# A change to a kernel

A Trainium2 kernel in Tile for eight cores. Each change is traced through the code before it is run; then its result is given, and at the end why.

## The inputs

From the reference program:

~~~python
kernel_name = 'mk_adaln_d1_jaxref_r8_c24b73'
~~~

The reference program's inputs, by name, type and shape, before any split over the cores:

~~~text
L0_attn_x: bfloat16 [4, 512, 256]
L0_attn_wq: bfloat16 [256, 256]
L0_attn_wk: bfloat16 [256, 256]
L0_attn_wv: bfloat16 [256, 256]
L0_attn_wo: bfloat16 [256, 256]
L0_ffn_gate_w: bfloat16 [32, 256]
L0_ffn_gate_up_proj: bfloat16 [32, 192, 256]
L0_ffn_down_proj: bfloat16 [32, 256, 96]
L0_ffn_shared_gate_w: bfloat16 [512, 256]
L0_ffn_shared_up_w: bfloat16 [512, 256]
L0_ffn_shared_down_w: bfloat16 [256, 512]
L0_ffn_shared_expert_gate_w: bfloat16 [1, 256]
L0_c: bfloat16 [4, 256]
L0_wmod: bfloat16 [256, 1536]
~~~

## The kernel

This version passes the check below.

~~~python
import concourse.bass as bass
import concourse.tile as tile
from concourse import mybir
from concourse.masks import make_identity
AF = mybir.ActivationFunctionType
ALU = mybir.AluOpType
AX = mybir.AxisListType
ET = mybir.EngineType
BF = mybir.dt.bfloat16
F32 = mybir.dt.float32
I32 = mybir.dt.int32
HEADROOM = 80.0
MAX_SPREAD = 148.0
FLAG_BITS = 0x3F7D70A4
EARLY = 3
GROUPS = [list(range(8))]
SIDES = ("left", "right")
def input_shard_spec():
    allc = ("core_a", "core_b", "hbm")
    return {
        "L0_attn_x": (("core_a", "core_b"), None, None),
        "L0_c": (("core_a", "core_b"), None),
        "L0_ffn_gate_up_proj": (allc, None, None),
        "L0_ffn_down_proj": (allc, None, None),
        "L0_ffn_shared_gate_w": (allc, None),
        "L0_ffn_shared_up_w": (allc, None),
        "L0_ffn_shared_down_w": (None, allc),
    }
def kernel(tc, ins, outs):
    nc = tc.nc
    x = ins["L0_attn_x"]
    wq, wk, wv, wo = (ins["L0_attn_w" + s] for s in "qkvo")
    gw = ins["L0_ffn_gate_w"]
    gu = ins["L0_ffn_gate_up_proj"]
    dn = ins["L0_ffn_down_proj"]
    sgw, suw, sdw = ins["L0_ffn_shared_gate_w"], ins["L0_ffn_shared_up_w"], ins["L0_ffn_shared_down_w"]
    segw = ins["L0_ffn_shared_expert_gate_w"]
    cin, wmod = ins["L0_c"], ins["L0_wmod"]
    out = outs[0]
    import contextlib
    with contextlib.ExitStack() as st:
        man = contextlib.ExitStack()
        man.enter_context(tc.manual_schedule(engines={ET.PE, ET.Activation, ET.DVE, ET.Pool}))
        cp = st.enter_context(tc.tile_pool(name="const", bufs=1))
        wp = st.enter_context(tc.tile_pool(name="work", bufs=2))
        pa = st.enter_context(tc.tile_pool(name="pacc", bufs=2, space=bass.MemoryType.PSUM))
        pt = st.enter_context(tc.tile_pool(name="ptp", bufs=2, space=bass.MemoryType.PSUM))
        pbx = [contextlib.ExitStack() for _ in range(2)]
        pbs = [pbx[i].enter_context(tc.tile_pool(name=f"pbig{i}", bufs=1, space=bass.MemoryType.PSUM, side=SIDES[i])) for i in range(2)]
        pms = [None, None]
        def to_moe(i):
            pbx[i].close()
            pms[i] = st.enter_context(tc.tile_pool(name=f"pmoe{i}", bufs=2, space=bass.MemoryType.PSUM, side=SIDES[i]))
        def big(i):
            return pbs[i % 2].tile([128, 1024], F32, name="big", tag="big")
        def acc():
            return pa.tile([128, 512], F32, name="acc", tag="acc")
        def tp(shape, dt):
            return pt.tile(shape, dt, name="tp", tag="tp")
        x_sb = cp.tile([128, 4, 256], BF, name="x_sb")
        xv = x[0].rearrange("(t p) d -> p t d", p=128)
        nc.sync.dma_start(out=x_sb[:, 0:2], in_=xv[:, 0:2])
        nc.scalar.dma_start(out=x_sb[:, 2:4], in_=xv[:, 2:4])
        w_sb = {nm: cp.tile([128, 2, 256], BF, name="w_sb_" + nm) for nm in "kqvo"}
        def wload(eng, nm, w):
            eng.dma_start(out=w_sb[nm][:], in_=w.rearrange("(b p) i -> p b i", p=128))
        cT = cp.tile([128, 2], BF, name="cT")
        nc.scalar.dma_start(out=cT[:], in_=cin[0].rearrange("(k p) -> p k", p=128))
        wload(nc.sync, "k", wk)
        wload(nc.scalar, "q", wq)
        wm = cp.tile([128, 2, 1536], BF, name="wm")
        wmv = wmod.rearrange("(k p) j -> p k j", p=128)
        gu_sb = cp.tile([128, 6, 256], BF, name="gu_sb")
        nc.sync.dma_start(out=wm[:, :, 0:512], in_=wmv[:, :, 0:512])
        nc.sync.dma_start(out=gu_sb[:], in_=gu.rearrange("e n d -> (e n) d").rearrange("(j p) d -> p j d", p=128))
        wload(nc.sync, "v", wv)
        dn_sb = cp.tile([128, 4, 2, 96], BF, name="dn_sb")
        nc.sync.dma_start(out=dn_sb[:].rearrange("p e b f -> p (e b) f"),
                          in_=dn.rearrange("e n d -> (e n) d").rearrange("(j p) d -> p j d", p=128))
        nc.sync.dma_start(out=wm[:, :, 512:1536], in_=wmv[:, :, 512:1536])
        sh_sb = cp.tile([128, 256], BF, name="sh_sb")
        nc.sync.dma_start(out=sh_sb[0:64], in_=sgw[:, :])
        nc.sync.dma_start(out=sh_sb[64:128], in_=suw[:, :])
        sd_sb = cp.tile([128, 2, 64], BF, name="sd_sb")
        nc.sync.dma_start(out=sd_sb[:], in_=sdw.rearrange("(b p) f -> p b f", p=128))
        gw_sb = cp.tile([33, 256], BF, name="gw_sb")
        nc.sync.dma_start(out=gw_sb[0:32], in_=gw[:, :])
        nc.sync.dma_start(out=gw_sb[32:33], in_=segw[:, :])
        wload(nc.sync, "o", wo)
        pid_sp = nc.sync.partition_id()
        own_sp = pid_sp % 2
        x_own = cp.tile([128, 2, 256], BF, name="x_own")
        nc.sync.dma_start(out=x_own[:], in_=x[0, bass.ds(own_sp * 256, 256), :].rearrange("(t p) d -> p t d", p=128))
        own_pe = nc.tensor.partition_id() % 2
        own_off = own_pe * 256
        wz = cp.tile([128, 512], BF, name="wz")
        ws = cp.tile([128, 1], F32, name="ws")
        wqT = cp.tile([128, 2, 16, 32], BF, name="wqT")
        wkT = cp.tile([128, 2, 16, 32], BF, name="wkT")
        identf = cp.tile([128, 128], F32, name="identf")
        ident = cp.tile([128, 128], BF, name="ident")
        mhalf = cp.tile([128, 4], F32, name="mhalf")
        ones16 = cp.tile([128, 1], F32, name="ones16")
        head = cp.tile([128, 1], F32, name="head")
        hmask = cp.tile([128, 4, 32], BF, name="hmask")
        bones = cp.tile([128, 80], F32, name="bones")
        bo4 = cp.tile([128, 4], F32, name="bo4")
        vaug = cp.tile([128, 4, 16, 17], BF, name="vaug")
        sel = cp.tile([128, 9, 128], BF, name="sel")
        modB = cp.tile([128, 6], F32, name="modB")
        gb = cp.tile([128, 256], F32, name="gb")
        gbr = cp.tile([128, 256], F32, name="gbr")
        gbm = cp.tile([128, 256], F32, name="gbm")
        gbn = cp.tile([128, 256], F32, name="gbn")
        screp = cp.tile([128, 2, 128], BF, name="screp")
        woT = cp.tile([128, 2, 256], BF, name="woT")
        gwf = cp.tile([128, 256], BF, name="gwf")
        cbs = [cp.tile([128, 128], BF, name=f"cb{t}") for t in range(2)]
        sdd = cp.tile([128, 2, 2, 64], BF, name="sdd")
        gwT = cp.tile([128, 2, 33], BF, name="gwT")
        gs_sb = cp.tile([128, 4, 4, 128], BF, name="gs_sb")
        ds_sb = cp.tile([128, 4, 256], BF, name="ds_sb")
        mv = cp.tile([128, 4, 2], F32, name="mv")
        h_tok = cp.tile([128, 4, 256], BF, name="h_tok")
        rstd = cp.tile([128, 4], F32, name="rstd")
        vcp, acp, gcp = nc.vector.tensor_copy, nc.scalar.copy, nc.gpsimd.tensor_copy
        def warm(n, cols=512):
            p = pt.tile([128, 512], F32, name="tp", tag="tp")
            for _ in range(n):
                nc.tensor.matmul(p[:, 0:cols], wz[:, 0:128], wz[:, 0:cols], start=True, stop=True)
        nc.vector.memset(wz[:], 0.0)
        nc.scalar.activation(ws[:], wz[:, 0:1], AF.Tanh)
        make_identity(nc, identf[:])
        nc.gpsimd.memset(mhalf[:], -0.5)
        nc.gpsimd.memset(bones[:], 0.0)
        nc.gpsimd.memset(hmask[:], 0.0)
        warm(6)
        nc.vector.memset(wkT[:], 0.0)
        nc.vector.memset(wqT[:], 0.0)
        qM = cp.tile([128, 2, 4, 4, 128], BF, name="qM")
        nc.gpsimd.memset(qM[:, 0, 2:4], 0.0)
        nc.gpsimd.memset(qM[:, 1], 0.0)
        bst = [cp.tile([128, 6], F32, name=f"bst{i}") for i in range(4)]
        def bn(i):
            nc.vector.bn_stats(bst[i][:], x_sb[:, i, :])
        def aggr(i):
            nc.vector.bn_aggr(mv[:, i, :], bst[i][:])
        def rs(i):
            nc.vector.tensor_scalar(rstd[:, i:i + 2], mv[:, i:i + 2, 1], 1e-5, None, op0=ALU.add)
            nc.gpsimd.tensor_tensor(rstd[:, i:i + 2], rstd[:, i:i + 2], mhalf[:, 0:2], op=ALU.pow)
        def norm(i):
            nc.vector.tensor_scalar(h_tok[:, i, :], x_sb[:, i, :], mv[:, i, 0:1], rstd[:, i:i + 1],
                                    op0=ALU.subtract, op1=ALU.mult)
        def wtr(nm, alloc=None):
            p = (alloc or tp)([128, 2, 256], BF)
            for k in range(2):
                for b in range(2):
                    nc.tensor.transpose(p[:, k, b * 128:(b + 1) * 128], w_sb[nm][:, b, k * 128:(k + 1) * 128], ident[:])
            return p
        def wev(p, dst, padded, engs):
            for k in range(2):
                if padded:
                    engs[k](dst[:, k, :, 0:16], p[:, k, :].rearrange("p (h d) -> p h d", d=16))
                else:
                    engs[k](dst[:, k, :], p[:, k, :])
        vcp(ident[:], identf[:])
        bn(0)
        bn(1)
        aggr(0)
        bn(2)
        aggr(1)
        rs(0)
        bn(3)
        aggr(2)
        aggr(3)
        rs(2)
        nc.vector.tensor_reduce(ones16[:], identf[:, 16:128:32], axis=AX.X, op=ALU.add)
        nc.vector.tensor_reduce(bo4[:], identf[:].rearrange("p (g r) -> p g r", g=4)[:, :, 0:16], axis=AX.X, op=ALU.add)
        nc.vector.tensor_scalar(head[:], ones16[:], HEADROOM, None, op0=ALU.mult)
        hc = cp.tile([128, 2], F32, name="hc")
        nc.vector.tensor_scalar(hc[:], cT[:], 0.5, None, op0=ALU.mult)
        thc = cp.tile([128, 2], F32, name="thc")
        nc.scalar.activation(thc[:], cT[:], AF.Tanh, scale=0.5)
        norm(0)
        norm(1)
        sc = cp.tile([128, 2], BF, name="sc")
        nc.vector.scalar_tensor_tensor(sc[:], thc[:], 1.0, hc[:], op0=ALU.add, op1=ALU.mult)
        wev(wtr("k"), wkT, True, (acp, acp))
        wev(wtr("q"), wqT, True, (acp, acp))
        norm(2)
        norm(3)
        modA = cp.tile([128, 4], F32, name="modA")
        pmA = tp([128, 4], F32)
        for q in range(2):
            for b in range(2):
                for k in range(2):
                    nc.tensor.matmul(pmA[:, 2 * q + b:2 * q + b + 1], wm[:, k, q * 256 + b * 128:q * 256 + b * 128 + 128],
                                     sc[:, k:k + 1], start=k == 0, stop=k == 1)
        vcp(modA[:, 0:2], pmA[:, 0:2])
        nc.vector.tensor_scalar(modA[:, 2:4], pmA[:, 2:4], 1.0, None, op0=ALU.add)
        vcp(hmask[:, :, 16], bo4[:])
        vcp(bones[:].rearrange("p (b r) -> p b r", r=20)[:, :, 0:4], bo4[:].unsqueeze(1).to_broadcast([128, 4, 4]))
        mine = [cp.tile([128, 3, 2, 128], BF, name=f"mine{k}") for k in range(2)]
        mine_d = cp.tile([128, 768], BF, name="mine_d")
        mine_s = cp.tile([128, 512], BF, name="mine_s")
        every = [cp.tile([128, 8, 768], BF, name=f"every{k}") for k in range(2)]
        every_d = cp.tile([128, 8, 768], BF, name="every_d")
        every_s = cp.tile([128, 8, 512], BF, name="every_s")
        def gutr(k):
            p = tp([128, 768], BF)[:] if k else pa.tile([128, 1024], BF, name="acc", tag="acc")[:, 0:768]
            for j in range(6):
                nc.tensor.transpose(p[:, j * 128:(j + 1) * 128], gu_sb[:, j, k * 128:(k + 1) * 128], ident[:])
            return p.rearrange("p (e g f c) -> p g f e c", e=4, g=2, f=3)
        def guev(p, k, g, cpy):
            cpy(mine[k][:, :, g, :].rearrange("p f (e c) -> p f e c", e=4), p[:, g])
        def spread(f, dst, src):
            with tc.collective(replica_groups=GROUPS, shared_outs=[dst[:]], sems=1, stream="w%d" % f) as cc:
                (recv,) = cc.sems
                inc = cc.remote_dma_broadcast_einops(dst[:], src, remote_sem=recv, repeat="R p f -> S p R f")
                cc.wait_inc(recv, inc, acquire=[dst[:]])
        hT = cp.tile([128, 2, 512], BF, name="hT")
        hb = [pbs[i].tile([128, 2048], BF, name="big", tag="big") for i in range(2)]
        hp = [hb[k][:, 0:512] for k in range(2)]
        def htr(i):
            for k in range(2):
                nc.tensor.transpose(hp[k][:, i * 128:(i + 1) * 128], h_tok[:, i, k * 128:(k + 1) * 128], ident[:])
        wvT = cp.tile([128, 2, 256], BF, name="wvT")
        dcp = cp.tile([128, 2, 3, 4, 32], BF, name="dcp")
        for i in range(4):
            htr(i)
        nc.vector.tensor_scalar(hT[:, 0, :], hp[0], modA[:, 2:3], modA[:, 0:1], op0=ALU.mult, op1=ALU.add)
        nc.scalar.activation(hT[:, 1, :], hp[1], AF.Identity, scale=modA[:, 3:4], bias=modA[:, 1:2])
        hold = {}
        pmS = cp.tile([128, 6], F32, name="pmS")
        def mod_a(qi):
            misc, q = hold["misc"], (3, 4, 2)[qi]
            for b in range(2):
                for k in range(2):
                    nc.tensor.matmul(misc[:, 2 * qi + b:2 * qi + b + 1], wm[:, k, q * 256 + b * 128:q * 256 + b * 128 + 128],
                                     sc[:, k:k + 1], start=k == 0, stop=k == 1)
        def mod_ev():
            vcp(pmS[:], hold["misc"][:, 0:6])
        def gwt_pe():
            for k in range(2):
                nc.tensor.matmul(hold["misc"][:, 64 + 33 * k:97 + 33 * k], gwf[:, k * 128:(k + 1) * 128], ident[:, 0:33], start=True, stop=True)
        def gwt_dve():
            vcp(gwT[:].rearrange("p k e -> p (k e)"), hold["misc"][:, 64:130])
        def gb_pe():
            p = hold["gb"] = acc()[:, 0:256]
            for k in range(2):
                nc.tensor.matmul(p, screp[:, k, :], wm[:, k, 1280:1536], start=k == 0, stop=k == 1)
        def gb_act():
            acp(gbr[:], hold["gb"])
        def mod_dve():
            sg = cp.tile([128, 2], F32, name="sga")
            mg = cp.tile([128, 2], F32, name="mga")
            src = pmS[:, 4:6]
            nc.vector.tensor_scalar(sg[:], src, 0.0, 2.0, op0=ALU.is_ge, op1=ALU.mult)
            nc.vector.tensor_scalar(mg[:], src, 0.25, None, op0=ALU.max)
            vcp(modB[:, 0:2], pmS[:, 0:2])
            nc.vector.scalar_tensor_tensor(mg[:], src, -1.0, mg[:], op0=ALU.mult, op1=ALU.max)
            nc.vector.tensor_scalar(modB[:, 2:4], pmS[:, 2:4], 1.0, None, op0=ALU.add)
            nc.vector.scalar_tensor_tensor(modB[:, 4:6], sg[:], -1.0, mg[:], op0=ALU.add, op1=ALU.mult)
            for b in range(2):
                nc.vector.tensor_scalar(w_sb["o"][:, b, :], w_sb["o"][:, b, :], modB[:, 4 + b:5 + b], None, op0=ALU.mult)
        nc.gpsimd.memset(vaug[:, :, :, 16:17], 1.0)
        kT = cp.tile([128, 4, 512], BF, name="kT")
        qT = cp.tile([128, 4, 256], BF, name="qT")
        kab = cp.tile([128, 4], F32, name="kab")
        ksum = cp.tile([128, 4], F32, name="ksum")
        qab = cp.tile([128, 4, 256], BF, name="qab")
        ubd = cp.tile([128, 4, 128], BF, name="ubd")
        def kproj(b, p):
            for k in range(2):
                nc.tensor.matmul(p, wkT[:, k, 4 * b:4 * b + 4, :].rearrange("p h d -> p (h d)"), hT[:, k, :], start=k == 0, stop=k == 1)
        def kevac(b, p, on_act):
            if on_act:
                nc.scalar.activation(kT[:, b, :], p, AF.Identity, bias=ones16[:], accum_out=ksum[:, b:b + 1])
            else:
                nc.vector.tensor_scalar(kT[:, b, :], p, ones16[:], 0.0, op0=ALU.add, op1=ALU.add, accum_out=ksum[:, b:b + 1])
        def kmax_r(b, eng=nc.vector):
            eng.tensor_reduce(kab[:, b:b + 1], kT[:, b, :], axis=AX.X, op=ALU.max, apply_absolute_value=True)
        def kmax_p(b, p):
            nc.vector.tensor_reduce(kab[:, b:b + 1], p, axis=AX.X, op=ALU.max, apply_absolute_value=True)
        def kmax_u(b):
            nc.vector.tensor_scalar(ubd[:, b, :], hmask[:].rearrange("p g r -> p (g r)"), kab[:, b:b + 1], -1.0, op0=ALU.mult, op1=ALU.mult)
        def kmax(b):
            kmax_r(b)
            kmax_u(b)
        pq = {}
        def qproj(b, slot):
            for k in range(2):
                nc.tensor.matmul(pq[b], wqT[:, k, 4 * b:4 * b + 4, :].rearrange("p h d -> p (h d)"),
                                 hT[:, k, bass.ds(own_off, 256)], start=slot == 0 and k == 0, stop=k == 1, skip_group_check=True)
        def qabs(b, src, n=1):
            nc.scalar.activation(qab[:, b:b + n, :].rearrange("p b q -> p (b q)"), src, AF.Abs)
        def bound(b):
            nc.tensor.matmul(pq[b], ubd[:, b, :], qab[:, b, :], start=False, stop=True, skip_group_check=True)
        def vproj(i2):
            p = tp([128, 2, 256], F32)
            for j in range(2):
                i = 2 * i2 + j
                for k in range(2):
                    nc.tensor.matmul(p[:, j, :], hT[:, k, i * 128:(i + 1) * 128], wvT[:, k, :], start=k == 0, stop=k == 1)
            return p
        def vevac(i2, p, cpy):
            cpy(vaug[:, 2 * i2:2 * i2 + 2, :, 0:16], p[:].rearrange("p t (h d) -> p t h d", d=16))
        units = [(t, b, gp) for t in range(2) for b in range(4) for gp in range(2)]
        sbuf = {}
        pv = {}
        def masked(u):
            return u >= 4
        def qmask(t, b, cpy=gcp, gs=range(4)):
            for g in gs:
                cpy(qM[32 * g:32 * g + 32, t, b, g, :], qT[32 * g:32 * g + 32, b, t * 128:(t + 1) * 128])
        def scores(u, s):
            t, b, gp = units[u]
            for kt in range(4):
                if masked(u):
                    nc.tensor.matmul(s[:, kt * 256:(kt + 1) * 256], kT[:, b, kt * 128:(kt + 1) * 128],
                                     qM[:, t, b, 2 * gp:2 * gp + 2, :].rearrange("p g q -> p (g q)"), start=True, stop=True)
                    continue
                for j in range(2):
                    g = 2 * gp + j
                    nc.tensor.matmul(s[:, j * 512 + kt * 128:j * 512 + (kt + 1) * 128],
                                     kT[32 * g:32 * g + 32, b, kt * 128:(kt + 1) * 128],
                                     qT[32 * g:32 * g + 32, b, t * 128:(t + 1) * 128], start=True, stop=True)
        def weigh(u, s, pr):
            nc.scalar.activation(pr[:], s[:], AF.Exp)
        def values(u, pr):
            t, b, gp = units[u]
            for j in range(2):
                h = 4 * b + 2 * gp + j
                for kt in range(4):
                    o = kt * 256 + j * 128 if masked(u) else j * 512 + kt * 128
                    nc.tensor.matmul(pv[t][:, h * 17:h * 17 + 17], pr[:, o:o + 128], vaug[:, kt, h, :], start=kt == 0, stop=kt == 3)
        prs = {}
        def expo(u):
            prs[u] = wp.tile([128, 1024], BF, name="pr", bufs=10)
            weigh(u, sbuf[u], prs[u])
        def snext(u, busy=0):
            sbuf[u] = big(u)
            if busy:
                nc.tensor.matmul(sbuf[u][:, 0:busy], wz[:, 0:128], wz[:, 0:busy], start=True, stop=True)
            scores(u, sbuf[u])
        def dum(t):
            if t not in pv:
                pv[t] = acc()
            for _ in range(2):
                nc.tensor.matmul(pv[t][:, 272:512], wz[:, 0:128], wz[:, 0:240], start=True, stop=True)
        def val(u):
            if units[u][0] not in pv:
                pv[units[u][0]] = acc()
            values(u, prs[u])
        def unit(u):
            expo(u)
            if u + 2 < len(units):
                snext(u + 2)
            val(u)
        def qevac(b, on_act=False):
            if on_act:
                nc.scalar.activation(qT[:, b, :], pq[b], AF.Identity, bias=head[:])
            else:
                nc.vector.tensor_scalar(qT[:, b, :], pq[b], head[:], None, op0=ALU.add)
        bonesv = bones[:, 0:64].rearrange("p (b h) -> p b h", h=16)
        kbd = cp.tile([128, 4, 128], BF, name="kbd")
        kmean = cp.tile([128, 4], F32, name="kmean")
        nmx = cp.tile([128, 1], F32, name="nmx")
        bnd = cp.tile([1, 1], F32, name="bnd")
        def check_a(part):
            if part == 0:
                nc.vector.tensor_scalar(kmean[:], ksum[:], 0.0, None, op0=ALU.max)
                nc.vector.scalar_tensor_tensor(kmean[:], ksum[:], -1.0, kmean[:], op0=ALU.mult, op1=ALU.max)
            else:
                nc.vector.scalar_tensor_tensor(kmean[:], kmean[:], 1.0 / 512.0, kab[:], op0=ALU.mult, op1=ALU.add)
                nc.vector.scalar_tensor_tensor(kbd[:, :, 0:16], bonesv, 1.0 / MAX_SPREAD, kmean[:].unsqueeze(2).to_broadcast([128, 4, 16]), op0=ALU.mult, op1=ALU.mult)
        def check_b():
            pc = hold["misc"]
            for b in range(4):
                nc.tensor.matmul(pc[:, 256:512], kbd[:, b], qab[:, b, :], start=b == 0, stop=b == 3)
        def check_m():
            nc.vector.tensor_reduce(nmx[:], hold["misc"][:, 256:512], axis=AX.X, op=ALU.max)
        def check_c():
            nc.tensor.matmul(hold["misc"][:, 16:32], nmx[:].to_broadcast([128, 128]), identf[:, 0:16], start=True, stop=True)
        def check_d():
            nc.vector.tensor_reduce(bnd[:], hold["misc"][0:1, 16:32], axis=AX.X, op=ALU.max)
        def rest_a_pe():
            pd = hold["pd"] = tp([128, 768], BF)
            for f in range(3):
                for b in range(2):
                    nc.tensor.transpose(pd[:, f * 256 + b * 128:f * 256 + (b + 1) * 128], dcp[:, b, f].rearrange("p e c -> p (e c)"), ident[:])
        def rest_a_dve():
            vcp(mine_d[:], hold["pd"][:])
        def rest_b_pe():
            ps = hold["ps"] = tp([128, 512], BF)
            for k in range(2):
                nc.tensor.transpose(ps[:, k * 128:(k + 1) * 128], sh_sb[:, k * 128:(k + 1) * 128], ident[:])
            for b in range(2):
                nc.tensor.transpose(ps[:, 256 + b * 128:256 + (b + 1) * 128], sdd[:, b].rearrange("p a f -> p (a f)"), ident[:])
        def rest_b_dve():
            vcp(mine_s[:], hold["ps"][:])
        def wo_pe():
            hold["wo"] = wtr("o")
        def wo_dve():
            wev(hold["wo"], woT, False, (vcp, vcp))
        def gate_b():
            nc.gpsimd.tensor_scalar(gbn[:], gbr[:], 0.0, -0.5, op0=ALU.is_ge, op1=ALU.add)
            nc.gpsimd.tensor_tensor(gbm[:], gbr[:], gbn[:], op=ALU.mult)
            nc.gpsimd.tensor_scalar(gbm[:], gbm[:], 0.125, 4.0, op0=ALU.max, op1=ALU.mult)
        def gate_c():
            nc.gpsimd.tensor_tensor(gb[:], gbm[:], gbn[:], op=ALU.mult)
        ds_g = cp.tile([128, 4, 256], BF, name="ds_g")
        def gated(gi):
            f, half = gi // 2, gi % 2
            w = every_d[:, half * 4:half * 4 + 4, f * 256:f * 256 + 256] if gi < 6 else ds_sb[:]
            nc.gpsimd.tensor_tensor(w if gi < 6 else ds_g[:], w, gb[:].unsqueeze(1).to_broadcast([128, 4, 256]), op=ALU.mult)
        for b in range(2):
            gcp(dcp[:, b], dn_sb[:, :, b, :].rearrange("p e (f c) -> p f e c", f=3))
        nc.gpsimd.memset(gwf[:], 0.0)
        nc.gpsimd.memset(sel[:], 0.0)
        gcp(gwf[0:33], gw_sb[:])
        for a in range(2):
            gcp(sdd[:, :, a, :], sd_sb[:])
        for t in range(2):
            nc.gpsimd.memset(cbs[t][:], 0.0)
        nc.gpsimd.memset(kbd[:], 0.0)
        gcp(screp[:], sc[:].unsqueeze(2).to_broadcast([128, 2, 128]))
        def kp(b):
            pk = tp([128, 512], F32)
            kproj(b, pk[:])
            return pk
        gp0 = gutr(0)
        pk0 = kp(0)
        q0 = acc()
        pq[0] = q0[:, 0:256]
        qproj(0, 0)
        for g in range(2):
            guev(gp0, 0, g, vcp)
        spread(0, every[0], mine[0][:].rearrange("p f g c -> p (f g c)"))
        kmax_p(0, pk0[:])
        qabs(0, pq[0])
        kmax_u(0)
        kevac(0, pk0[:], True)
        pk1 = kp(1)
        kmax_p(1, pk1[:])
        q1 = acc()
        pq[1] = q1[:, 0:256]
        qproj(1, 0)
        bound(0)
        pk2 = kp(2)
        qevac(0)
        kmax_u(1)
        qabs(1, pq[1])
        kevac(1, pk1[:], True)
        snext(0)
        snext(1)
        bound(1)
        pwv = wtr("v")
        q2 = acc()
        pq[2], pq[3] = q2[:, 0:256], q2[:, 256:512]
        qproj(2, 0)
        qproj(3, 1)
        kevac(2, pk2[:], False)
        expo(0)
        qevac(1)
        kmax_r(2)
        kmax_u(2)
        wev(pwv, wvT, False, (vcp, vcp))
        qabs(2, q2[:], 2)
        pk3 = kp(3)
        snext(2)
        bound(2)
        pv0_ = vproj(0)
        qevac(2)
        qmask(0, 2)
        qmask(1, 0)
        kevac(3, pk3[:], False)
        kmax_r(3)
        kmax_u(3)
        check_a(0)
        check_a(1)
        expo(1)
        snext(3)
        expo(2)
        vevac(0, pv0_, acp)
        pv1_ = vproj(1)
        hold["misc"] = acc()
        snext(4)
        bound(3)
        qevac(3)
        qmask(0, 3, vcp, (0, 1))
        qmask(0, 3, gcp, (2, 3))
        for b in range(1, 4):
            qmask(1, b)
        for qi in range(3):
            mod_a(qi)
        gwt_pe()
        expo(3)
        snext(5)
        check_b()
        check_m()
        expo(4)
        snext(6)
        gp1 = gutr(1)
        check_c()
        vevac(1, pv1_, vcp)
        check_d()
        expo(5)
        for g in range(2):
            guev(gp1, 1, g, vcp)
        spread(3, every[1], mine[1][:].rearrange("p f g c -> p (f g c)"))
        snext(7)
        expo(6)
        for u in range(2):
            val(u)
        fl = nc.values_load(bnd[0:1, 0:1].bitcast(I32), engines=[ET.PE, ET.DVE, ET.Activation], skip_runtime_bounds_check_because="bits of a float >= 0, only compared")
        for u in range(2, EARLY):
            val(u)
        nmz = cp.tile([128, 2, 4, 4, 32], BF, name="nmz")
        keep = cp.tile([128, 1], F32, name="keep")
        with tc.If(fl > FLAG_BITS), nc.allow_low_precision(reason="the row max may be rounded to bf16"):
            nc.vector.memset(nmz[:], 0.0)
            nc.vector.tensor_scalar(keep[:], ones16[:], -1.0, 1.0, op0=ALU.mult, op1=ALU.add)
            for t in range(2):
                for b in range(4):
                    for g in range(4):
                        s = sbuf[6 + g // 2][:, 512 * (g % 2):512 * (g % 2) + 512]
                        nc.tensor.matmul(s, qT[32 * g:32 * g + 16, b, t * 128:(t + 1) * 128], kT[32 * g:32 * g + 16, b, :], start=True, stop=True)
                        nc.vector.tensor_reduce(nmz[:, t, b, g, 16:17], s, axis=AX.X, op=ALU.max, negate=True)
            for t in range(2):
                for b in range(4):
                    s = sbuf[6 + b % 2][:, 0:128]
                    nc.tensor.matmul(s, nmz[:, t, b].rearrange("p g r -> p (g r)"), ident[:], start=True, stop=True)
                    nc.vector.scalar_tensor_tensor(qT[:, b, t * 128:(t + 1) * 128], qT[:, b, t * 128:(t + 1) * 128], keep[:], s,
                                                   op0=ALU.mult, op1=ALU.add)
            for t in range(2):
                for b in range(4):
                    if t or b > 1:
                        qmask(t, b, vcp)
            for u in range(7):
                scores(u, sbuf[6 + u % 2])
                weigh(u, sbuf[6 + u % 2], prs[u])
            for u in range(EARLY):
                values(u, prs[u])
            scores(7, sbuf[7])
        gcp(sel[0:32, 0:8].rearrange("p r (e f) -> p (r e) f", f=32), ident[0:32, 0:32].unsqueeze(2).to_broadcast([32, 32, 32]))
        nc.gpsimd.memset(sel[32:33, 8], 1.0)
        esv = every_s[:].rearrange("p (s a) f -> p s a f", a=2)
        def relayout():
            for a in range(2):
                gcp(gs_sb[:, :, :, 64 * a:64 * a + 64], esv[:, :, a, 0:256].rearrange("p s (c f) -> p s c f", f=64))
            for a in range(2):
                gcp(ds_sb[64 * a:64 * a + 64], esv[64 * a:64 * a + 64, :, a, 256:512])
        x1 = [cp.tile([128, 256], F32, name=f"x1_{t}") for t in range(2)]
        state = [{}, {}]
        def wtile(t, shape, dt, nm):
            state[t][nm] = wp.tile(shape, dt, name=nm)
            return state[t][nm]
        def pvv(t):
            return pv[t][:, 0:272].rearrange("p (h d) -> p h d", d=17)
        def dve0r(t):
            rz = wtile(t, [128, 16, 1], F32, "rz")
            nc.vector.reciprocal(rz[:], pvv(t)[:, :, 16:17])
        def dve0m(t):
            at = wtile(t, [128, 16, 16], BF, "at")
            nc.vector.tensor_tensor(at[:], pvv(t)[:, :, 0:16], state[t]["rz"][:].to_broadcast([128, 16, 16]), op=ALU.mult)
        def dve0(t):
            dve0r(t)
            dve0m(t)
        def pe0(t):
            p = state[t]["p"] = pa.tile([128, 2, 128], BF, name="acc", tag="acc") if t else tp([128, 2, 128], BF)
            for k in range(2):
                nc.tensor.transpose(p[:, k, :], state[t]["at"][:].rearrange("p h d -> p (h d)")[:, k * 128:(k + 1) * 128], ident[:])
        def dve1(t):
            vcp(wtile(t, [128, 2, 128], BF, "atT")[:], state[t]["p"][:])
        def pe1(t):
            p = state[t]["p"] = tp([128, 256], F32)
            for k in range(2):
                nc.tensor.matmul(p[:], state[t]["atT"][:, k, :], woT[:, k, :], start=k == 0, stop=k == 1)
        def dve2(t):
            nc.vector.tensor_tensor(x1[t][:], state[t]["p"][:], x_own[:, t, :], op=ALU.add)
            b6 = wtile(t, [128, 6], F32, "b6")
            mv2 = wtile(t, [128, 2], F32, "mv2")
            nc.vector.bn_stats(b6[:], x1[t][:])
            nc.vector.bn_aggr(mv2[:], b6[:])
            rs2 = wtile(t, [128, 1], F32, "rs2")
            nc.vector.tensor_scalar(rs2[:], mv2[:, 1:2], 1e-5, None, op0=ALU.add)
            nc.gpsimd.tensor_tensor(rs2[:], rs2[:], mhalf[:, 0:1], op=ALU.pow)
        def dve3(t):
            h2 = wtile(t, [128, 256], F32, "h2")
            nc.vector.tensor_scalar(h2[:], x1[t][:], state[t]["mv2"][:, 0:1], state[t]["rs2"][:], op0=ALU.subtract, op1=ALU.mult)
        def pe3(t):
            p = state[t]["p"] = tp([128, 2, 128], F32)
            for k in range(2):
                nc.tensor.transpose(p[:, k, :], state[t]["h2"][:, k * 128:(k + 1) * 128], identf[:])
        def dve4(t):
            p = state[t]["p"]
            h2T = wtile(t, [128, 2, 128], BF, "h2T")
            h2L = wtile(t, [128, 2, 128], BF, "h2L")
            h2Tf = wtile(t, [128, 2, 128], F32, "h2Tf")
            for k in range(2):
                if t:
                    nc.scalar.activation(h2Tf[:, k, :], p[:, k, :], AF.Identity, scale=modB[:, 2 + k:3 + k], bias=modB[:, k:k + 1])
                else:
                    nc.vector.tensor_scalar(h2Tf[:, k, :], p[:, k, :], modB[:, 2 + k:3 + k], modB[:, k:k + 1], op0=ALU.mult, op1=ALU.add)
            (acp if t else vcp)(h2T[:], h2Tf[:])
        def dve4l(t):
            nc.vector.tensor_tensor(state[t]["h2L"][:], state[t]["h2Tf"][:], state[t]["h2T"][:], op=ALU.subtract)
        def pe4h(t):
            pl = state[t]["p5"] = tp([128, 33], F32)
            for k in range(2):
                nc.tensor.matmul(pl[:], state[t]["h2T"][:, k, :], gwT[:, k, :], start=k == 0, stop=False)
        def pe4l(t):
            for k in range(2):
                nc.tensor.matmul(state[t]["p5"][:], state[t]["h2L"][:, k, :], gwT[:, k, :], start=False, stop=k == 1)
        def pe4(t):
            pe4h(t)
            pe4l(t)
        def dve5a(t):
            pl = state[t]["p5"]
            m8 = wtile(t, [128, 8], F32, "m8")
            nc.vector.max(m8[:], pl[:, 0:32])
            nm = wtile(t, [128, 1], F32, "nm")
            nc.vector.tensor_scalar(nm[:], m8[:, 0:1], -0.5 if t else -1.0, None, op0=ALU.mult)
        def soft(t, part):
            st_ = state[t]
            pl, m8, nm = st_["p5"], st_["m8"], st_["nm"]
            if part == 0:
                ex = wtile(t, [128, 32], F32, "ex")
                z = wtile(t, [128, 1], F32, "z")
                tg = wtile(t, [128, 1], F32, "tg")
                if t:
                    nc.scalar.activation(ex[:], pl[:, 0:32], AF.Tanh, scale=0.5, bias=nm[:])
                else:
                    nc.scalar.activation(ex[:], pl[:, 0:32], AF.Exp, bias=nm[:], accum_out=z[:])
                nc.scalar.activation(tg[:], pl[:, 32:33], AF.Tanh, scale=0.5)
                if t:
                    dn1 = wtile(t, [128, 32], F32, "dn1")
                    nc.vector.tensor_scalar(dn1[:], ex[:], -1.0, 1.0, op0=ALU.mult, op1=ALU.add)
            elif part == 1 and t:
                nc.vector.reciprocal(st_["dn1"][:], st_["dn1"][:])
            elif part == 2 and t:
                nc.vector.scalar_tensor_tensor(st_["ex"][:], st_["ex"][:], 1.0, st_["dn1"][:], op0=ALU.add, op1=ALU.mult, accum_out=st_["z"][:])
            elif part == 3:
                em = wtile(t, [128, 32], F32, "em")
                s4 = wtile(t, [128, 1], F32, "s4")
                nc.vector.scalar_tensor_tensor(em[:], pl[:, 0:32], m8[:, 3:4], st_["ex"][:], op0=ALU.is_ge, op1=ALU.mult, accum_out=s4[:])
                cb = state[t]["cb"] = cbs[t]
                nc.vector.tensor_scalar(cb[:, 32:33], st_["tg"][:], 1.0, 0.5, op0=ALU.add, op1=ALU.mult)
            elif part == 4:
                den = wtile(t, [128, 1], F32, "den")
                nc.vector.tensor_scalar(den[:], st_["z"][:], 1e-20, st_["s4"][:], op0=ALU.mult, op1=ALU.add)
            elif part == 5:
                nc.vector.reciprocal(st_["den"][:], st_["den"][:])
            elif part == 6:
                nc.vector.tensor_scalar(st_["cb"][:, 0:32], st_["em"][:], st_["den"][:], None, op0=ALU.mult)
        def dve5b(t):
            for part in range(7):
                soft(t, part)
        def pe5(t):
            p = state[t]["p"] = tp([128, 128], BF)
            nc.tensor.transpose(p[:], state[t]["cb"][:], ident[:])
        def dve6(t):
            vcp(wtile(t, [128, 128], BF, "cbT")[:], state[t]["p"][:])
        def w_pe(t, c):
            if "wt" not in state[t]:
                wtile(t, [128, 9, 128], BF, "wt")
            r0, n = 4 * c, (4, 4, 1)[c]
            p = state[t]["wp", c] = tp([128, n, 128], F32)
            for r in range(n):
                nc.tensor.matmul(p[:, r, :], sel[:, r0 + r, :], state[t]["cbT"][:], start=True, stop=True)
        def w_ev(t, c):
            r0, n = 4 * c, (4, 4, 1)[c]
            acp(state[t]["wt"][:, r0:r0 + n, :], state[t]["wp", c][:])
        gus, hhs = {}, {}
        y = {}
        def gate_up(t, gi, gs=(0, 1)):
            f, half = gi // 2, gi % 2
            h2T = state[t]["h2T"]
            for g in gs:
                s = gus[t, gi, g] = pms[G.index((t, gi)) % 2].tile([128, 512], F32, name="gu", tag="gu")
                for r4 in range(4):
                    for k in range(2):
                        if gi < 6:
                            lw = every[k][:, half * 4 + r4, f * 256 + g * 128:f * 256 + (g + 1) * 128]
                        else:
                            lw = gs_sb[:, r4, 2 * k + g, :]
                        nc.tensor.matmul(s[:, r4 * 128:(r4 + 1) * 128], lw, h2T[:, k, :], start=k == 0, stop=k == 1)
        aas, bbs = {}, {}
        def silu(t, gi):
            aas[t, gi] = wp.tile([128, 512], BF, name="aa", bufs=3)
            nc.scalar.activation(aas[t, gi][:], gus[t, gi, 0][:], AF.Silu)
        def glu_b(t, gi):
            bbs[t, gi] = wp.tile([128, 512], BF, name="bb", bufs=3)
            nc.vector.tensor_tensor(bbs[t, gi][:], aas[t, gi][:], gus[t, gi, 1][:], op=ALU.mult)
        def glu_h(t, gi):
            half = gi % 2
            wt = state[t]["wt"]
            hh = wp.tile([128, 4, 128], BF, name="hh", bufs=3)
            wsl = wt[:, half * 4:half * 4 + 4, :] if gi < 6 else wt[:, 8:9, :].to_broadcast([128, 4, 128])
            nc.vector.tensor_tensor(hh[:], bbs[t, gi][:].rearrange("p (r q) -> p r q", r=4), wsl, op=ALU.mult)
            hhs[t, gi] = hh
        def glu_aw(t, gi):
            aw = aas[t, gi, 1] = wp.tile([128, 4, 128], BF, name="aw", bufs=1)
            nc.vector.tensor_tensor(aw[:], aas[t, gi][:].rearrange("p (r q) -> p r q", r=4),
                                    state[t]["wt"][:, 8:9, :].to_broadcast([128, 4, 128]), op=ALU.mult)
        def glu_hw(t, gi):
            aw = aas[t, gi, 1]
            hh = hhs[t, gi] = wp.tile([128, 4, 128], BF, name="hh", bufs=3)
            for r in range(2):
                nc.vector.tensor_tensor(hh[:, 2 * r:2 * r + 2, :], aw[:, 2 * r:2 * r + 2, :],
                                        gus[t, gi, 1][:, 256 * r:256 * r + 256].rearrange("p (r q) -> p r q", r=2), op=ALU.mult)
        def down(t, gi):
            f, half = gi // 2, gi % 2
            def rw(r4, lo, hi):
                return every_d[:, half * 4 + r4, f * 256 + lo:f * 256 + hi] if gi < 6 else (ds_g if t else ds_sb)[:, r4, lo:hi]
            if t and gi > 2:
                if gi == 3:
                    y["h"] = [acc(), tp([128, 512], F32)]
                for c in range(2):
                    for r4 in range(4):
                        nc.tensor.matmul(y["h"][c][:, 0:128], hhs[t, gi][:, r4, :], rw(r4, c * 128, c * 128 + 128),
                                         start=(gi == 3 and r4 == 0), stop=(gi == 6 and r4 == 3))
                return
            if t not in y:
                y[t] = acc()
            for r4 in range(4):
                nc.tensor.matmul(y[t][:, 0:256], hhs[t, gi][:, r4, :], rw(r4, 0, 256),
                                 start=(gi == 0 and r4 == 0), stop=(gi == (2 if t else 6) and r4 == 3))
        outv = out.rearrange("b s d -> (b s) d").rearrange("(r a p) d -> a p r d", r=8, a=2, p=128)
        def accum(t):
            yo = wp.tile([128, 256], F32, name="yo")
            nc.vector.tensor_tensor(yo[:], y[t][:, 0:256], gb[:], op=ALU.mult)
            return yo
        def share(om, oe, parts):
            n = 128 // parts
            sl = [slice(c * n, c * n + n) for c in range(parts)]
            with tc.collective(replica_groups=GROUPS, shared_outs=[oe[v] for v in sl], sems=parts, stream="o%d" % parts) as cc:
                incs = [cc.remote_dma_broadcast_einops(oe[v], om[v], remote_sem=r, repeat="R p f -> S p R f")
                        for v, r in zip(sl, cc.sems)]
                for v, r, inc in zip(sl, cc.sems, incs):
                    cc.wait_inc(r, inc, acquire=[oe[v]])
        om = [cp.tile([128, 256], BF, name=f"om{t}") for t in range(2)]
        oe = [cp.tile([128, 8, 256], BF, name=f"oe{t}") for t in range(2)]
        def finish0():
            nc.gpsimd.tensor_tensor(om[0][:], accum(0)[:], x1[0][:], op=ALU.add)
            share(om[0], oe[0], 1)
            for r0, r1 in ((0, 3), (3, 6), (6, 8)):
                nc.sync.dma_start(out=outv[0][:, r0:r1], in_=oe[0][:, r0:r1])
        def partial():
            nc.gpsimd.tensor_tensor(x1[1][:], accum(1)[:], x1[1][:], op=ALU.add)
        def finish1():
            cs = [slice(c * 128, c * 128 + 128) for c in range(2)]
            for c in range(2):
                nc.vector.tensor_tensor(om[1][:, cs[c]], y["h"][c][:, 0:128], x1[1][:, cs[c]], op=ALU.add)
            share(om[1], oe[1], 4)
            for c in range(4):
                (nc.sync, nc.scalar)[c % 2].dma_start(out=outv[1][32 * c:32 * c + 32], in_=oe[1][32 * c:32 * c + 32])
        def run(t, *fs):
            for f in fs:
                f(t)
        snext(8)
        expo(7)
        mod_ev()
        gwt_dve()
        mod_dve()
        for u in range(EARLY, 6):
            val(u)
        snext(9)
        expo(8)
        val(6)
        val(7)
        wo_pe()
        snext(10)
        expo(9)
        dve0(0)
        wo_dve()
        run(0, pe0, dve1)
        snext(11)
        expo(10)
        run(0, pe1)
        run(0, dve2)
        val(8)
        snext(12)
        expo(11)
        val(9)
        rest_a_pe()
        rest_a_dve()
        spread(1, every_d, mine_d[:])
        run(0, dve3)
        snext(13)
        expo(12)
        val(10)
        snext(14)
        expo(13)
        run(0, pe3, dve4, dve4l)
        val(11)
        snext(15)
        expo(14)
        G = [(t, g) for t in range(2) for g in range(7)]
        to_moe(0)
        val(12)
        val(13)
        expo(15)
        to_moe(1)
        val(14)
        gate_up(0, 0, (0,))
        run(0, pe4, dve5a)
        dve5b(0)
        gate_up(0, 0, (1,))
        gate_up(0, 1)
        gb_pe()
        val(15)
        silu(0, 0)
        silu(0, 1)
        run(1, dve0r)
        run(0, pe5, dve6)
        rest_b_pe()
        w_pe(0, 0)
        w_ev(0, 0)
        gb_act()
        glu_b(0, 0)
        rest_b_dve()
        spread(2, every_s, mine_s[:])
        gate_b()
        gate_up(0, 2)
        silu(0, 2)
        w_pe(0, 1)
        w_ev(0, 1)
        run(1, dve0m)
        run(1, pe0)
        glu_h(0, 0)
        N = len(G)
        for i, (t, g) in enumerate(G):
            nx = G[i + 2] if i + 2 < N else None
            if i == 0:
                gate_up(0, 3, (0,))
                down(t, g)
            elif i == 1:
                gate_up(0, 3, (1,))
            elif i == 6:
                gate_up(*nx)
                down(t, g)
                run(1, pe5, dve6)
                gate_up(*G[i + 3], (0,))
            elif i == 7:
                gate_up(*nx, (1,))
                gate_up(*G[i + 3], (0,))
            elif i == 8:
                gate_up(*nx, (1,))
            elif i == 4:
                gate_up(*nx)
                run(1, pe4)
            elif i == N - 3:
                gate_up(*nx, (1,))
            elif nx:
                gate_up(*nx)
            if nx and i != N - 3 and i:
                silu(*nx)
            if i == 0:
                w_pe(0, 2)
                w_ev(0, 2)
            if i == N - 4:
                gate_up(*G[N - 1], (0,))
                silu(*G[N - 1])
            if i + 1 == N - 1:
                glu_aw(*G[i + 1])
                glu_hw(*G[i + 1])
            elif i + 1 < N:
                if i != 1:
                    glu_b(*G[i + 1])
                if i == 0:
                    run(1, dve1, pe1)
                if i == 3:
                    run(1, dve4l)
                if i == 4:
                    run(1, dve5a)
                if i == 5:
                    soft(1, 3)
                    soft(1, 4)
                if i == N - 4:
                    partial()
                if i == 6:
                    w_pe(1, 0)
                    w_ev(1, 0)
                glu_h(*G[i + 1])
            if i == 1:
                run(1, dve3)
            if i == 4:
                for part in range(3):
                    soft(1, part)
            if i == 7:
                finish0()
            if i == 5:
                soft(1, 5)
                soft(1, 6)
            if i == 0:
                glu_b(0, 2)
                run(1, dve2)
            if i != 6 and i:
                down(t, g)
            if i == 2:
                run(1, pe3, dve4)
            if i in (3, 4, 5):
                gated(i)
            if i == 8:
                gated(6)
            if i == 1:
                relayout()
                gate_c()
            if i == 6 or i == 8:
                w_pe(1, i // 2 - 2)
                w_ev(1, i // 2 - 2)
            if i == N - 1:
                finish1()
        man.close()
~~~

## The check

Each version is built for the chip and then run in the instruction-level simulator with its race detector on. The run must end, and the outputs must be finite and agree with the reference within bounds. A version can fail by a data race, a semaphore race, a deadlock, NaN or inf, wrong values, a read of memory that it has not written, or a refusal by the build. The simulator fills memory that was never written with NaN and refuses most reads of bytes that still belong to an earlier tile. Tile gives a tile its slot at its first write; tiles of one tag take their slots in the order in which the code first writes them, while other ready work may be reordered; a deadlock over slots is found when the kernel is built.

## Change 1, to the kernel above

~~~diff
--- before.py
+++ after.py
@@ -12,7 +12,7 @@
 HEADROOM = 80.0
 MAX_SPREAD = 148.0
 FLAG_BITS = 0x3F7D70A4
-EARLY = 3
+EARLY = 4
 GROUPS = [list(range(8))]
 SIDES = ("left", "right")
 def input_shard_spec():
@@ -502,6 +502,7 @@
         expo(4)
         snext(6)
         gp1 = gutr(1)
+        val(0)
         check_c()
         vevac(1, pv1_, vcp)
         check_d()
@@ -511,7 +512,7 @@
         spread(3, every[1], mine[1][:].rearrange("p f g c -> p (f g c)"))
         snext(7)
         expo(6)
-        for u in range(2):
+        for u in range(1, 2):
             val(u)
         fl = nc.values_load(bnd[0:1, 0:1].bitcast(I32), engines=[ET.PE, ET.DVE, ET.Activation], skip_runtime_bounds_check_because="bits of a float >= 0, only compared")
         for u in range(2, EARLY):
~~~

### Trace

1. Hunk by hunk.
   - `EARLY = 3` becomes 4. It bounds `for u in range(2, EARLY)`, the replay `for u in range(EARLY)` inside the `tc.If`, and `for u in range(EARLY, 6)` after it.
   - `val(0)` is added between `gp1 = gutr(1)` and `check_c()`. It touches `pv[0]` (PSUM, tag `acc`, 2 slots), `prs[0]` and `vaug`.
   - `for u in range(2)` becomes `range(1, 2)`, so only `val(1)` stays there.

2. Which units run, and how often? The old order was 0, 1 \| 2 \| If \| 3, 4, 5. The new order is 0 \| 1 \| 2, 3 \| If \| 4, 5, with 6 and 7 later as before. Each unit is evaluated once outside the branch. Inside the branch, `values(u, prs[u])` replays u = 0..3, the same four done before it. The counts agree.

3. Is `prs[3]` ready for the earlier `val(3)`? `expo(3)` stands right after `gwt_pe()`, well before the branch. The tag has `bufs=10`, so `prs[0]` to `prs[9]` occupy ten slots, and no slot is wanted again before `prs[10]`, after the branch. This closes.

4. Which slot does `pv[0]` take at its new first write? The `acc` tiles in code order are gp0 (slot 0), q0 (1), q1 (0), q2 (1), misc (0), `pv[0]` (1). Slot 1 must be released by q2, whose last accesses are `bound(3)` and `qevac(3)`, both before `expo(3)`. `gutr(1)` uses `tp`, not `acc`. misc stays in the other slot, so `check_c` is not displaced. The allocation order is the same as before, and no wait cycle forms here.

5. What does `val(0)` read? `units[0]` is (0, 0, 0), so t = 0, b = 0, gp = 0 and h = 0, 1. The line is `nc.tensor.matmul(pv[t][:, h * 17:h * 17 + 17], pr[:, o:o + 128], vaug[:, kt, h, :], start=kt == 0, stop=kt == 3)`. With `masked(0)` false, o is 0, 128, 256, 384 for j = 0 and 512 to 896 for j = 1. All of `prs[0]` is written by `expo(0)`. The moving operand is `vaug[:, 0..3, 0..1, 0:17]`, four key tiles each.

6. Who has written those `vaug` bytes by then?
   - Column 16 of every tile and head comes from `nc.gpsimd.memset(vaug[:, :, :, 16:17], 1.0)`.
   - Columns 0 to 15 come only from `vevac`: `cpy(vaug[:, 2 * i2:2 * i2 + 2, :, 0:16], ...)`. `vevac(0, pv0_, acp)` fills kt = 0, 1 and stands before `snext(4)`. `vevac(1, pv1_, vcp)` fills kt = 2, 3.
   - In the new text the order is `gp1 = gutr(1)`, `val(0)`, `check_c()`, `vevac(1, pv1_, vcp)`. So kt = 2 and 3 of heads 0 and 1 are read before the sole line that fills their columns 0 to 15.

7. Could timing rescue this, with DVE filling the bytes before PE reads them? Dependencies are tracked from the traced access order. At `val(0)` there is no prior writer of `vaug[:, 2:4, 0:2, 0:16]` to wait on, and the later `vevac(1)` becomes a write after a read, so DVE is held until the PE matmuls have read. The schedule of PE and DVE is also manual, in code order. The read therefore precedes the write on every schedule. No data race arises, since the pair is ordered, only in the wrong direction.

8. Is there any earlier whole-tile fill of `vaug`? It is a `const` tile with `bufs=1`. A search of the setup shows memsets for `wz`, `mhalf`, `wkT`, `wqT`, `qM`, `bones`, `hmask`, `gwf`, `sel`, `cbs` and `kbd`. For `vaug` there is only the column-16 one. The bytes are never-written memory, which the simulator holds as NaN.

9. Would the later replay hide it? The `tc.If(fl > FLAG_BITS)` body recomputes units 0 to 3, but it runs only when the spread check trips. Even then the first read has already happened.

10. Other places: `val(1)`, `val(2)` and `val(3)` all follow `vevac(1)`, so their `vaug` reads are complete. Does holding `vevac(1)` behind `val(0)` deadlock? `val(0)` needs only `expo(0)`, `vevac(0)` and slot 1, all issued earlier, so PE advances and DVE follows. The new matmuls use the same operands and shapes as before, so the build has nothing new to refuse.

11. Forecast: the certain fault is that `val(0)` reads the kt = 2, 3 value columns of `vaug` before `vevac(1, pv1_, vcp)` writes them. If that read were let through, NaN would enter `pv[0]` columns 0 to 15 and 17 to 32, then `at` and the output. The unwritten read is met first, so the version fails as a read of memory never written, with NaN as its consequence.

Verdict before the run: it reads memory that it has not written, or goes out of bounds (chance of passing: 3 in 100).

### Result

The version read memory that it had not written, or went out of bounds.

~~~text
concourse.bass_interp.WorkerFailure: Worker process crashed during simulation: 1 (exit code 1), 3 (exit code 1), 4 (exit code 1), 6 (exit code 1), 8 (exit code 1)
Worker 1 raised RuntimeError: Attempt to read data for sbuf tensor vaug_160 (id: 31) accessed memory that's partially uninitialized
(The other workers' errors are in this exception's `raised`, and on stderr.)
~~~

## Trying a fix

Step 6 already found it: the partially uninitialized sbuf tensor vaug_160 (id: 31) is `vaug`, whose key tiles 2 and 3 the added `val(0)` reads before `vevac(1, pv1_, vcp)`. The repair keeps `EARLY = 4` and moves `val(0)` directly behind that line.

~~~diff
--- before.py
+++ after.py
@@ -503,7 +503,7 @@
         snext(6)
         gp1 = gutr(1)
-        val(0)
         check_c()
         vevac(1, pv1_, vcp)
+        val(0)
         check_d()
         expo(5)
~~~

All of `vaug` is then written before its first read. TensorE waits in `val(0)` for `vevac(1, pv1_, vcp)`, which needs only `vproj(1)`, issued earlier, so no cycle arises. `pv[0]` still follows `misc` in the `acc` order, and units 0 to 3 still match the replay under `EARLY = 4`. The remaining risk is a second fault hidden by the first, perhaps around the earlier `val(3)`; its operands look ready. Chance of passing: 95 in 100.

The patched version passed the check.

The run confirms that the build and the order pass, though not on a chip, and not that the replay ran. The patch cures the fault and keeps `EARLY = 4`. It gives up `val(0)` ahead of `check_c()`; by the code, moving `vevac(1, pv1_, vcp)` above `val(0)` would also serve. "needs only `vproj(1)`" is false: the manual order also puts `check_m()` first on VectorE, and it needs `check_b()`. No cycle arises.

## Why change 1 failed

The order of the code decides the case: a traced read can wait only for writers traced before it, so the later `vevac(1, pv1_, vcp)` becomes a write after the read. In the first kernel `val(0)` stood after `expo(6)`, past that line, and this protected it.

A chip would be harmed, by the code: the matmuls at kt = 2 and 3 would sum whatever SBUF held into `pv[0]`; only the `tc.If` replay, when taken, would recompute it.

The trace in hindsight. Step 6 decided it, and it holds. Step 7 rightly shows that dependency tracking cannot turn the pair round, and step 8 that no whole-tile fill comes first, so in key tiles 2 and 3 only column 16 is written beforehand. Step 10 is wrong that `val(0)` needs only `expo(0)`, `vevac(0)` and slot 1: it also reads column 16, which a memset on Pool fills, and the manual order puts `gutr(1)` and the earlier TensorE work first. None of that waits for `vevac(1)`, so its conclusion that no deadlock arises stands. Recounted: heads 0 and 1 take `pv[0]` columns 0 to 33, with value columns 0 to 15 and 17 to 32, as step 11 says. Ten `pr` slots hold `prs[0]` to `prs[9]`, as step 3 says. The failing version was built and reached the simulator, which bears out step 4 that no deadlock over slots forms. The patched version keeps one `val(0)` and the `EARLY` of 4, which bears out step 2's counts outside the branch. Its pass does not show that the replay ran, so the replay count rests on the code alone.

To carry over. When a consumer is moved earlier in the code of a Tile kernel, manually ordered or not, list every piece of each operand it reads and check that the write of each piece stands above its new place. A buffer filled in halves, such as `vaug`, may be only half written there.
